# A change to a kernel

A Trainium2 kernel in raw Bass. Each change is traced through the code before it is run; then its result is given, and at the end why.

## The inputs

The reference program's inputs, by name, type and shape:

~~~text
x: float32 [64, 64, 256]
cond_1024: float32 [64, 256]
mask_Bx1x1xS_ff0: float32 [64, 1, 1, 64]
L0_cond_c_attn_w: float32 [256, 768]
L0_cond_c_attn_b: float32 [768]
L0_cond_c_proj_w: float32 [256, 256]
L0_cond_c_proj_b: float32 [256]
L0_cond_uk_w: float32 [256, 256]
L0_cond_uk_b: float32 [256]
L0_cond_uv_w: float32 [256, 256]
L0_cond_uv_b: float32 [256]
L0_attn_Wq: float32 [256, 256]
L0_attn_bq: float32 [256]
L0_attn_Wk: float32 [256, 256]
L0_attn_bk: float32 [256]
L0_attn_Wv: float32 [256, 256]
L0_attn_bv: float32 [256]
L0_attn_gamma: float32 [256]
L0_attn_beta: float32 [256]
L0_cond2_Wx: float32 [256, 1024]
L0_cond2_Wh: float32 [256, 1024]
L0_cond2_b: float32 [1024]
L0_ffn_w_gate: float32 [704, 256]
L0_ffn_w_up: float32 [704, 256]
L0_ffn_w_down: float32 [256, 704]
~~~

## The kernel

This version passes the check below. Parts that the changes do not touch are left out, as marked.

~~~python
from contextlib import ExitStack
import concourse.bass as bass
from concourse import mybir
from concourse.alu_op_type import AluOpType as ALU
F32 = mybir.dt.float32
F16 = mybir.dt.float16
BF16 = mybir.dt.bfloat16
ACT = mybir.ActivationFunctionType
AX = mybir.AxisListType
B = 64
S = 64
D = 256
# ... lines 13 to 16 left out
P = 128
C = D // P
NT = B * S // P
KEYS = S + 1
# ... lines 21 to 26 left out
BIASES = [("attn", 3 * D // P, 0), ("proj", C, 3 * D), ("bk", C, 4 * D), ("bv", C, 5 * D), ("lstm", GC, 6 * D)]
BIAS_C = sum(n for _, n, _ in BIASES)
W_A = 32.0
W_P = 32.0
W_L = 16.0
W_G = 8.0
W_D = 8.0
SCORE = W_A * W_A * HD ** 0.5
MASK_OUT = -10000.0
EPS_DENOM = 1e-6
EPS_LN = 1e-5
NUDGE = 1.0 - 2.0 ** -24
MAGIC = 2.0 ** 22
DRAM_IN = ["x", "cond_1024", "mask_Bx1x1xS_ff0", "L0_cond_c_attn_w", "L0_cond_c_attn_b",
# ... lines 41 to 47 stand in the diff
        self.loop, self.b, self.parity = loop, b, b % 2
    def number(self):
        return self.b if self.loop is None else self.loop * 2 + self.b
    def pair(self):
        return self.b // 2 if self.loop is None else self.loop + self.b // 2
    def count(self, nth=1, per=1, back=0):
        c = per * (self.b - back) + nth
        return c if self.loop is None else self.loop * (2 * per) + c
    def pair_count(self, back=0):
        c = 16 * (self.b // 2 - back + 1)
        return c if self.loop is None else self.loop * 16 + c
def after(eng, sem, value):
    if isinstance(value, int) and value <= 0:
        return
    eng.wait_ge(sem, value)
def pipeline(eng, depth, step, first=4):
    last = NT - 2
    def at(n):
        step([Tile(None, n - k) if 0 <= n - k < NT else None for k in range(depth)])
    for n in range(first):
        at(n)
    with eng.Fori(0, (last - first) // 2) as loop:
        for odd in range(2):
            step([Tile(loop, first + odd - k) for k in range(depth)])
    for n in range(last, NT + depth - 1):
# ... lines 73 to 80 left out
    def __init__(self, sb, name, n, room=None, small=None):
# ... lines 82 to 87 left out
    def round(self, dve, src, n, work, count, magnet_ready, ready_count, steps=range(1, STEPS + 1)):
# ... lines 89 to 95 left out
            4: lambda: dve.scalar_tensor_tensor(out=blocks(self.value, n), in0=src, scalar=NUDGE,
                                                in1=spread(self.inverse, n), op0=ALU.mult, op1=ALU.mult),
            5: lambda: dve.scalar_tensor_tensor(out=v, in0=mag, scalar=1.25 * MAGIC, in1=v, op0=ALU.max, op1=ALU.subtract),
            6: lambda: dve.scalar_tensor_tensor(out=v, in0=mag, scalar=1.25 * MAGIC, in1=v, op0=ALU.max, op1=ALU.subtract),
        }
        for k in steps:
            if k > 1:
                dve.wait_ge(work, count(k - 1))
            if k == self.SCALED + 1:
                dve.wait_ge(magnet_ready, ready_count)
            run[k]().then_inc(work, 1)
def build(nc, inp, out):
    with ExitStack() as ctx:
# ... lines 109 to 115 stand in the diff
        return ctx.enter_context(nc.semaphore(name))
    pair01 = ctx.enter_context(nc.psum_tensor("bank01", [P, 2 * 512], F32))
    bank2 = ctx.enter_context(nc.psum_tensor("bank2", [P, 512], F32))
    bank = [pair01[:, 0:512], pair01[:, 512:1024], bank2[:, :]]
    wide = ctx.enter_context(nc.psum_tensor("bank345", [P, 3 * 512], F32))
    bank += [wide[:, 512 * i:512 * i + 512] for i in range(3)]
    pair67 = ctx.enter_context(nc.psum_tensor("bank67", [P, 2 * 512], F32))
    bank += [pair67[:, 0:512], pair67[:, 512:1024]]
# ... lines 124 to 129 stand in the diff
    x1_steps = x1_dram.rearrange("(b s) d -> s b d", s=S)
    out_steps = out.rearrange("b s d -> s b d")
    bias_dram = nc.dram_tensor("bias_rows", (3, 3 * D + 3 * D + G4), BF16, kind="Internal").ap()
    vimg_dram = nc.dram_tensor("image_values", (B, 2 * H * SLOT), F16, kind="Internal").ap()
    ident = sb("ident", [P, P])
    ident16 = sb("ident16", [P, P], F16)
    head_mask = sb("head_mask", [P, P])
    head_col = sb("head_col", [P, P // HD])
    causal = sb("causal", [P, KEYS])
    ones_bf = sb("ones_bf", [96, P], BF16)
    neg_half = sb("neg_half", [P, 1])
    eps_ln = sb("eps_ln", [P, 1])
    x1T16 = [sb(f"x1T16_{i}", [P, C, B, S], F16) for i in range(2)]
# ... lines 143 to 150 left out
    lin16 = sb("lin16", [P, 2, C, 3 * D], F16)
    wx16 = sb("wx16", [P, 2, C, G4], F16)
    wh16 = sb("wh16", [P, 2, C, G4], F16)
    gu16 = sb("gu16", [P, 2, C, 2 * FF], F16)
    dn16 = sb("dn16", [P, 2, FFC, D], F16)
    img_wT = sb("img_wT", [P, C, 2 * D])
    img_b = sb("img_b", [B, 2 * D])
    cond_sb = sb("cond_sb", [B, D])
    condT = sb("condT", [P, C, B])
    img_rows = sb("img_rows", [B, 2 * D])
    kimg16 = sb("kimg16", [B, H, 4, HD], F16)
    vimg16 = sb("vimg16", [B, 2, H, SLOT], F16)
    kimgT = sb("kimgT", [P, H // 2, B], F16)
# ... lines 164 to 170 stand in the diff
    kT = sb("kT", [P, H // 2, 2, KEYS], F16)
    v16 = sb("v16", [KEYS, 2, 2, 2, H, SLOT], F16)
    mask_in = sb("mask_in", [P, 2, S])
    add_mask = sb("add_mask", [P, KEYS])
    prob = sb("prob", [P, H, KEYS])
    row_max = sb("row_max", [P, H])
    p16 = sb("p16", [P, 2, H, KEYS], F16)
    pT = sb("pT", [KEYS, 2, 2, 4, P], F16)
    o_rec = bank[5][:, 512 - H:512]
    o_sum = sb("o_sum", [P, H, HD])
    o_rows = sb("o_rows", [P, H, HD])
    onT16 = sb("onT16", [P, 2, D], F16)
    y_rows = sb("y_rows", [P, D])
# ... lines 184 to 201 left out
    sig = sb("sig", [P, 6 * B])
    tan_g = sb("tan_g", [P, 2 * B])
    cell = sb("cell", [P, 2 * B])
    fc = sb("fc", [P, 2 * B])
    ig = sb("ig", [P, 2 * B])
    warm = sb("warm", [P, 1])
    tan_c = [bank[e][:, 6 * B:8 * B] for e in range(2)]
    h_rows = sb("h_rows", [P, 2, 2, P])
    h16 = sb("h16", [P, 2, C, B], F16)
    fp4_x = Fp4(sb, "x", D, small=(bank[2][:, 0:D // BLK], bank[2][:, D // BLK:2 * D // BLK]))
    fp4_h = Fp4(sb, "h", FF, small=(wide[:, 2 * FF:2 * FF + FF // BLK], wide[:, 2 * FF + FF // BLK:2 * FF + 2 * FF // BLK]))
    xq = sb("xq", [P, D])
    xqT16 = sb("xqT16", [P, 2, D], F16)
    hqT16 = sb("hqT16", [P, 2, FFC, P], F16)
    ffn_room = sb("ffn_room", [P, 3 * FFC * D])
    at = 0
    ffn = []
    for n in (FF, FF, FF, FF, FFC * P, 2 * D, 2 * D):
        ffn.append(ffn_room[:, at:at + n])
        at += n
    gate_sig, silu, up_rows, hid, hq = ffn[0:5]
    x1_res, out_rows = [a.rearrange("p (q d) -> p q d", q=2) for a in ffn[5:7]]
    fp4_w = {k: Fp4(sb, f"w_{k}", FFC * D, (ffn_room[:, FFC * D * i:FFC * D * (i + 1)],
                                            hqT16[:, :, :, :].rearrange("p a k n -> p (a k n)").bitcast(BF16)))
# ... lines 226 to 232 stand in the diff
        rstd_ready z_ready zg_ready xb_ready x1_ready x1_ps x1T_hi x1T_lo x1_stored
        gates_ps sig_if sig_o tanh_g i_g cell_ready tanh_c h_ready h_hi h_lo
# ... lines 235 to 241 stand in the diff
    pT_sb = [sem(f"pT_sb{g}") for g in range(4)]
    x1_loaded = [sem(f"x1_loaded{i}") for i in range(2)]
    out_stored = [sem(f"out_stored{i}") for i in range(2)]
    w_loaded = {k: sem(f"w_loaded_{k}") for k in ("img_b",) +
                ("attn", "proj", "wx", "wh", "wq", "wk", "wv", "uk", "uv", "gate", "up", "down", "small", "cond", "bias_cols",
                 "bias")}
    block = ctx.enter_context(nc.Block())
    rows = lambda w: w.rearrange("(c p) n -> p c n", p=P)
    JOBS = ["attn", "uk", "uv", "proj", "wq", "wk", "wv"]
    prob_room = prob[:, :, :].rearrange("p h k -> p (h k)")
    raw_of = {"attn": x1T_room[0][:, 0:6 * D], "proj": x1T_room[0][:, 6 * D:8 * D],
              "wq": x1T_room[0][:, 8 * D:10 * D], "wk": x1T_room[0][:, 10 * D:12 * D],
              "wv": x1T_room[0][:, 12 * D:14 * D], "wx": x1T_room[1][:, 0:2 * G4], "wh": x1T_room[1][:, 2 * G4:4 * G4],
# ... lines 255 to 308 left out
    def unit_source(eng, k, u, i_ps):
        if i_ps is None:
# ... lines 311 to 314 left out
    def ffn_units(t4, place):
        return FFN_AT.get((t4.b, place), []) if t4 and t4.loop is None else []
    FFN_AT = {(NT - 2, "outer"): range(0, 2), (NT - 2, "heads"): range(2, 4), (NT - 1, "outer"): range(4, 6),
              (NT - 1, "ctx"): range(6, 8), (NT - 1, "mean"): range(8, 10), (NT - 1, "end"): range(10, 12)}
    SCALE_AT = {1: "down", 3: "gate", 5: "up"}
    parts3 = ((0, 0), (0, 1), (1, 0))
    def x1_part(eng, t, part):
        src = bank[2][:, D:2 * D].rearrange("p (c n) -> p c n", c=C)
        dst = [x1T16[i][:, :, bass.ds(t.number() * 2, 2), :].rearrange("p c b s -> p c (b s)") for i in range(part + 1)]
        if part == 0:
            last = eng.copy(dst[0], src)
# ... lines 326 to 328 left out
    def mask_count(t):
        c = 32 * (t.b // 2 + 1)
        return c if t.loop is None else t.loop * 32 + c
    def out_count(t):
        c = 32 * (t.b // 2)
        return c if t.loop is None else t.loop * 32 + c
    def probs_copy(eng, copy, t, g):
        eng.wait_ge(s["pT_ps"], t.count(g + 1, 4))
        after(eng, s["pv_ps"], t.count(g - 1, 4))
        copy(pT[:, g % 2, :, :, :].rearrange("k a r n -> k (a r n)"), bank[3 + g % 2].bitcast(F16)[0:KEYS, :])\
# ... lines 339 to 346 left out
    def _(sp):
# ... lines 348 to 353 left out
        sp.dma_start(cond_sb[:, :], cond).then_inc(w_loaded["cond"], 16)
        load_matrices("attn", "uk", "uv")
        at = 0
        for (name, n, _), b in zip(BIASES, (attn_b, proj_b, bk, bv, lstm_b)):
            sp.dma_start(bias_cols[:, at:at + n], b.rearrange("(p c) -> p c", c=n),
                         allow_slow_non_contiguous=True).then_inc(w_loaded["bias_cols"], 16)
            at += n
        load_matrices("proj", "wq", "wk", "wv")
        sp.dma_start(img_b[:, 0:D], uk_b.partition_broadcast(B)).then_inc(w_loaded["img_b"], 16)
        sp.dma_start(img_b[:, D:2 * D], uv_b.partition_broadcast(B)).then_inc(w_loaded["img_b"], 16)
        sp.wait_ge(s["bias_work"], 8)
        at = 0
        for name, n, row in BIASES:
# ... lines 367 to 373 stand in the diff
                     allow_slow_non_contiguous=True).then_inc(small, 16)
        sp.wait_ge(s["bias_stored"], 16 * len(BIASES))
        for i in range(3):
            sp.dma_start(bias_rows[32 * i:32 * i + 1, :], bias_dram[i:i + 1, 0:6 * D]).then_inc(w_loaded["bias"], 16)
            sp.dma_start(bias_bf["lstm"][32 * i:32 * i + 1, :, :, :],
                         bias_dram[i:i + 1, 6 * D:].rearrange("o (j h u) -> o h j u", j=4, h=2)).then_inc(w_loaded["bias"], 16)
        def late_loads():
            sp.dma_start(raw("down", C, FF), rows(w_down)).then_inc(w_loaded["down"], 16)
            sp.dma_start(raw("wx", C, G4), rows(lstm_wx)).then_inc(w_loaded["wx"], 16)
            sp.dma_start(raw("wh", C, G4), rows(lstm_wh)).then_inc(w_loaded["wh"], 16)
            sp.wait_ge(s["consts_dve"], 1)
            for k, w in (("gate", w_gate), ("up", w_up)):
                sp.dma_start(raw(k, FFC, D)[:, 0:FFC - 1, :],
                             w[0:P * (FFC - 1), :].rearrange("(c p) n -> p c n", p=P)).then_inc(w_loaded[k], 16)
                sp.dma_start(raw(k, FFC, D)[0:FFR, FFC - 1, :], w[P * (FFC - 1):FF, :]).then_inc(w_loaded[k], 16)
        def step(tiles):
# ... lines 390 to 398 stand in the diff
                    sp.dma_start(mask_in[64 * b:64 * b + 64, q, :], row.partition_broadcast(S)).then_inc(mask_loaded[q], 16)
                if t1.loop is None and t1.b == 0:
                    sp.wait_ge(s["vimg_ready"], 1)
                    sp.dma_start(vimg_dram, vimg16[:, :, :, :].rearrange("b t h c -> b (t h c)")).then_inc(s["vimg_stored"], 16)
                    sp.wait_ge(s["vimg_stored"], 16)
                after(sp, s["pv_ps"], t1.count(4, 4, back=2))
                sp.dma_start(v16[S:KEYS, q].rearrange("k b t h c -> k b (t h c)"),
                             vimg_dram[bass.ds(t1.number() * 2, 2), :].rearrange("(o b) n -> o b n", o=1))\
                    .then_inc(vimg_loaded[q], 16)
                if t1.loop is None and t1.b == 0:
                    late_loads()
            if t3:
                after(sp, s["xb_ready"], t3.count(back=1))
                sp.dma_start(x_res[:, :], x_tiles[t3.number()]).then_inc(xres_loaded, 16)
            if t5:
                sp.wait_ge(s["x1_ready"], t5.count())
                sp.dma_start(x1_tiles[t5.number()], x1_rows[:, :]).then_inc(s["x1_stored"], 16)
        pipeline(sp, 5, step, first=10)
        sp.wait_ge(s["x1_stored"], 16 * NT)
        def step(tiles):
            _, _, _, t = tiles
            if t:
                q = t.parity
                after(sp, s["out_ready"], t.count(back=2))
                if t.loop is None and t.b == 0:
                    sp.wait_ge(s["ffn_done"], len(ffn_plan))
                for e in range(2):
                    sp.dma_start(x1_res[64 * e:64 * e + 64, q, :], x1_steps[t.number() * 2 + e]).then_inc(x1_loaded[q], 16)
                after(sp, s["out_ready"], t.count())
                for e in range(2):
                    sp.dma_start(out_steps[t.number() * 2 + e], out_rows[64 * e:64 * e + 64, q, :]).then_inc(out_stored[q], 16)
        pipeline(sp, 4, step, first=6)
        for q in range(2):
            sp.wait_ge(out_stored[q], 16 * NT)
    @block.gpsimd
    def _(pool):
        pool.memset(ident[:, :], 0.0).then_inc(s["ident_zero"], 1)
        pool.wait_ge(s["ident_zero"], 1)
        pool.affine_select(out=ident[:, :], in_=ident[:, :], compare_op=ALU.not_equal, fill=1.0, base=0,
# ... lines 438 to 450 left out
        c = causal[0:S, 0:S]
        pool.affine_select(out=c, in_=c, compare_op=ALU.is_ge, fill=MASK_OUT * SCORE, base=0,
                           pattern=[[-1, S]], channel_multiplier=1).then_inc(s["ident_zero"], 1)
# ... lines 454 to 468 left out
        def step(tiles):
# ... lines 470 to 474 left out
            if t1:
                after(pool, s["scores_ps"], t1.count(2, 2, back=1))
                pool.tensor_copy(kT[:, :, :, S:KEYS].rearrange("p h b o -> p h (b o)"),
                                 kimgT[:, :, bass.ds(t1.number() * 2, 2)]).then_inc(s["kimg_in"], 1)
            if t5:
# ... lines 480 to 484 left out
                after(pool, s["x1_stored"], t5.count(per=16, nth=16, back=1))
                pool.tensor_tensor(x1_rows[:, :], zg_rows[:, :], xb_rows[:, :], ALU.add).then_inc(s["x1_ready"], 1)
            if t4:
                pool.wait_ge(xres_loaded, t4.count(per=16, nth=16))
                after(pool, s["x1_ready"], t4.count(back=1))
                pool.tensor_tensor(xb_rows[:, :], x_res[:, :], beta_sb[:, :], ALU.add).then_inc(s["xb_ready"], 1)
                if t4.loop is None and t4.b in SCALE_AT:
# ... lines 492 to 521 left out
    def _(pe):
        pe.wait_ge(s["consts_pool"], 1)
        pe.wait_ge(w_loaded["cond"], 16)
        for c in range(C):
            last = pe.transpose(bank[6][:, B * c:B * c + B], cond_sb[:, P * c:P * c + P], ident[0:B, 0:B])
        last.then_inc(s["cond_ps"], 1)
        ps_units = [p for p in plan if p[3] is not None]
        for k, u, i, i_ps in ps_units:
# ... lines 530 to 532 left out
            for dst, src in u[0](bank[SETUP_BANKS[i_ps % len(SETUP_BANKS)]]):
                p = src.shape[0]
                last = pe.transpose(dst, src, ident[0:p, 0:p])
            last.then_inc(s["w_ps"], 1)
            if k == "uv":
                pe.wait_ge(s["w_done"], i + 1)
                pe.wait_ge(s["img_work"], 1)
                for c in range(C):
                    last = pe.matmul(bank[7][0:B, :], condT[:, c, :], img_wT[:, c, :], start=c == 0, stop=c == C - 1)
                last.then_inc(s["img_ps"], 1)
            if k == "wv":
                pe.wait_ge(s["img_work"], 6)
                pe.wait_ge(s["consts_dve"], 2)
                k16 = kimg16[:, :, :, :].rearrange("b (g e) r d -> b g (e r d)", e=2)
                dst = bank[6].bitcast(F16)
                for g in range(H // 2):
                    last = pe.transpose(dst[:, B * g:B * g + B], k16[:, g, :], ident16[0:B, 0:B])
                last.then_inc(s["kimg_ps"], 1)
        def product(dst, lhs, rhs, first):
            for c in range(C):
                for a, b in parts3:
                    last = pe.matmul(dst, lhs(a, c), rhs(b, c), start=first and c == 0 and a == b,
                                     stop=c == C - 1 and (a, b) == parts3[-1], skip_group_check=True)
# ... lines 556 to 567 stand in the diff
                pe.wait_ge(s["consts_pool"], 2)
                pe.wait_ge(w_loaded["bias"], 16 * 6)
                pe.wait_ge(s["setup_done"], 1)
            after(pe, s["x1T_lo"], t.count(back=5))
            lhs = lambda a, c: xT16[:, a, P * c:P * c + P]
            for dst, lo, hi in ((bank[2], 0, 2 * D), (bank[1][:, 0:D], 2 * D, 3 * D)):
                if lo:
                    after(pe, s["o_added"], t.count(back=2))
                bias(dst, "attn", lo, hi)
                last = product(dst, lhs, lambda b, c: attn16[:, b, c, lo:hi], False)
# ... lines 578 to 583 stand in the diff
                    last = pe.transpose(dst.bitcast(F16)[:, P * g:P * g + P], rows[:, g0 + g, :], ident16[:, :])
                last.then_inc(s[done], 1)
        def scores_ready(t, e):
            if e == 0:
                pe.wait_ge(s["qT_sb"], t.count())
                pe.wait_ge(s["kT_sb"], t.count())
                pe.wait_ge(s["kimg_in"], t.count())
                pe.wait_ge(s["v_lo"], t.count())
            else:
                pe.wait_ge(s["masked"], t.count(1, 2))
        def scores(t, e):
            for g in range(4):
                for b in range(2):
# ... lines 597 to 613 left out
        def attend(t, g):
            pe.wait_ge(pT_sb[g], t.count())
            if g == 0:
                pe.wait_ge(s["v_lo"], t.count())
                pe.wait_ge(vimg_loaded[t.parity], t.pair_count())
                after(pe, s["o_norm"], t.count(back=1))
            for r in range(4):
# ... lines 621 to 623 left out
                for a, n in ((0, 2), (1, 1)):
                    for b in range(2):
                        q = slice(64 * b, 64 * b + 64)
                        out = dst[q, slot, 0:n, :]
                        last = pe.matmul(out if n == 2 else out[:, 0, :], pT[:, g % 2, a, r, q],
                                         v16[:, t.parity, b, 0:n, head, 0:HD + 1] if n == 2
                                         else v16[:, t.parity, b, 0, head, 0:HD + 1],
                                         start=a == 0, stop=True, skip_group_check=True)
            last.then_inc(s["pv_ps"], 1)
        def rows_transpose(t, dst, src, ready, done):
            pe.wait_ge(s[ready], t.count())
            for c in range(C):
                last = pe.transpose(dst[:, P * c:P * c + P], src[:, P * c:P * c + P], ident[:, :])
# ... lines 637 to 671 left out
        def ffn_transpose(t4, place):
            for i in ffn_units(t4, place):
                if i == 0:
                    pe.wait_ge(s["scaled_w"], len(FP4_JOBS))
                    pe.wait_ge(s["o_added"], NT)
                if i >= len(FFN_BANKS):
                    pe.wait_ge(s["ffn_done"], i - len(FFN_BANKS) + 1)
                for dst, src in ffn_plan[i][0](bank[FFN_BANKS[i % len(FFN_BANKS)]]):
                    p = src.shape[0]
                    last = pe.transpose(dst, src, ident[0:p, 0:p])
# ... lines 682 to 684 left out
        def lstm_bias(t, e):
            after(pe, s["h_lo"], t.count(e, 2))
            for h in range(2):
                pe.matmul(bank[e][B * h:B * h + B, :], ones_bf[:, 0:B], bias_bf["lstm"][:, h, :, :], start=True, stop=False,
                          skip_group_check=True)
        def lstm_products(t, e):
            at = t.number() * 2 + e
            for c in range(C):
                for m, a in parts3:
                    for h in range(2):
                        last = pe.matmul(bank[e][B * h:B * h + B, :], x1T16[m][:, c, :, at], half_cols(wx16, a, c, h),
                                         start=False, stop=True, skip_group_check=True)
            return last
        def lstm_state(t, e):
            for done, parts in (("h_hi", ((0, 0), (0, 1))), ("h_lo", ((1, 0),))):
                pe.wait_ge(s[done], t.count(e + 1, 2))
                for c in range(C):
                    for m, a in parts:
                        for h in range(2):
                            last = pe.matmul(bank[e][B * h:B * h + B, :], h16[:, m, c, :], half_cols(wh16, a, c, h),
                                             start=False, stop=True, skip_group_check=True)
# ... lines 706 to 713 stand in the diff
                qkv(t1)
            if t4:
                outer(t4)
                ffn_transpose(t4, "outer")
            if t2:
                probs_transpose(t2, 0)
                probs_transpose(t2, 1)
            if t1:
                qk_transpose(t1)
            if t4:
                linear_out(t4)
                for place in ("ctx", "mean"):
                    ffn_transpose(t4, place)
# ... lines 727 to 745 left out
            if t5:
                if not t4:
                    ffn_transpose(t5, "end")
                    pe.wait_ge(s["ffn_done"], max(i for i in range(len(ffn_plan)) if FFN_BANKS[i % len(FFN_BANKS)] == 0) + 1)
                    lstm_bias(Tile(None, 0), 0)
                    lstm_state(Tile(None, 0), 0)
# ... lines 752 to 779 left out
        def h_transpose(t, e):
            pe.wait_ge(s["h_ready"], t.count(e + 1, 2))
            pe.transpose(bank[e][:, 0:P], h_rows[:, t.parity, e, :], ident[:, :]).then_inc(s["hT_ps"], 1)
        def hq_transpose(t):
# ... lines 784 to 786 left out
            for k in range(FFC):
                last = pe.transpose(pair67[:, P * k:P * k + P], hq[:, P * k:P * k + P], ident[:, :])
# ... lines 789 to 797 left out
        pe.wait_ge(s["x1T_lo"], NT)
        pe.wait_ge(s["ffn_done"], len(ffn_plan))
        lstm_products(Tile(None, 0), 0).then_inc(s["gates_ps"], 1)
        def step(tiles):
            t1, t2, t3, t4 = tiles
            if t1 and not (t1.loop is None and t1.b == 0):
# ... lines 804 to 814 left out
            if t1 and t1.b < NT - 1:
                lstm_input(Tile(None, t1.b + 1), 0)
# ... lines 817 to 826 left out
        for n in range(NT + 3):
            step([Tile(None, n - k) if 0 <= n - k < NT else None for k in range(4)])
    @block.scalar
    def _(act):
        for k, u, i, i_ps in plan:
            src = unit_source(act, k, u, i_ps)
            if u[3] is None:
                continue
            act.activation(u[2], src, ACT.Copy, scale=u[4]).then_inc(s["w_hi"], 1)
        def split_hi(k, dst):
            loaded(act, k)
            act.activation(dst[:, 0], raw(k, C, G4), ACT.Copy).then_inc(s["split_hi"], 1)
        def magnet(k):
            act.wait_ge(s["quant_w"], FP4_JOBS.index(k) * Fp4.STEPS + Fp4.SCALED)
            fp4_w[k].magnitude(act, N_FP4[k]).then_inc(s["magnet_w"], 1)
        chores = {(0, 0): lambda: split_hi("wx", wx16), (1, 0): lambda: split_hi("wh", wh16), (1, 1): lambda: magnet("down"),
                  (4, 1): lambda: magnet("gate"), (7, 1): lambda: magnet("up")}
# ... lines 844 to 849 stand in the diff
                after(act, s[free], t.count(back=1))
            act.copy(dst, src).then_inc(s[done], 1)
        def exp(t, e):
            act.wait_ge(s["shifted"], t.count(e + 1, 2))
            r = slice(8 * e, 8 * e + 8)
            act.activation(prob[:, r, :], prob[:, r, :], ACT.Exp, scale=1.0 / SCORE).then_inc(s["probs"], 1)
        def probs_hi(t, e):
            r = slice(8 * e, 8 * e + 8)
            act.wait_ge(s["probs"], t.count(e + 1, 2))
            after(act, s["pT_ps"], t.count(2 * e + 2, 4, back=1))
            act.copy(p16[:, 0, r, :], prob[:, r, :]).then_inc(s["p_hi"], 1)
        def ffn_hi(t4, *places):
            for i in [i for place in places for i in ffn_units(t4, place)]:
                act.wait_ge(s["ffn_ps"], i + 1)
                _, ps, dst, _, factor = ffn_plan[i]
                act.activation(dst, ps(bank[FFN_BANKS[i % len(FFN_BANKS)]]), ACT.Copy, scale=factor).then_inc(s["ffn_hi"], 1)
        def step(tiles):
            t1, t2, t3, t4, t5 = tiles
            if t3:
                after(act, s["o_norm"], t3.count(back=1))
                act.wait_ge(s["pv_ps"], t3.count(4, 4))
                act.copy(o_sum[:, 0:O_SLOTS, :], o_ps5[:, :, 1, 0:HD])
# ... lines 872 to 879 stand in the diff
            if t4:
                act.wait_ge(s["q2_ps"], t4.count())
                after(act, s["ctx_ps"], t4.count(back=1))
                for m in range(C):
                    last = act.activation(q2T[:, m, :], bank[7][:, D + P * m:D + P * m + P], ACT.Relu,
                                          bias=bq_sb[:, m:m + 1], scale=1.0 / W_L)
                last.then_inc(s["q2_sb"], 1)
                act.wait_ge(s["kv2_ps"], t4.count())
                after(act, s["kv_ps"], t4.count(back=1))
                act.activation(k2[:, :], bank[6][:, 0:D], ACT.Relu, scale=1.0 / W_L).then_inc(s["k2_sb"], 1)
                act.activation(v2[:, :, 0:P], bank[6][:, D:2 * D].rearrange("p (c n) -> p c n", c=C), ACT.Copy,
                               scale=1.0 / W_L).then_inc(s["v2_sb"], 1)
            ffn_hi(t4, "outer")
# ... lines 893 to 895 left out
            if t1:
                hi(t1, qk16[:, :, 0, :], bank[2].rearrange("p (h d) -> p h d", d=HD), "qkv_ps", "qk_hi", "kT_ps")
            if t2:
                probs_hi(t2, 1)
            if t1:
                after(act, s["pv_ps"], t1.count(4, 4, back=2))
                for b in range(2):
                    last = act.copy(v16[0:S, t1.parity, b, 0, :, 0:HD],
                                    bank[1][64 * b:64 * b + 64, 0:D].rearrange("p (h d) -> p h d", d=HD))
                last.then_inc(s["v_hi"], 1)
            if t2:
                probs_copy(act, act.copy, t2, 0)
                probs_copy(act, act.copy, t2, 1)
            if t1:
                act.wait_ge(s["qT_ps"], t1.count())
                after(act, s["scores_ps"], t1.count(2, 2, back=1))
                act.copy(qT[:, :, :], bank[0].bitcast(F16).rearrange("p (g n) -> p g n", n=P)).then_inc(s["qT_sb"], 1)
            if t3:
# ... lines 914 to 919 stand in the diff
                after(act, s["yT_ps"], t3.count(back=1))
                act.activation(y_rows[:, :], bank[7][:, 0:D], ACT.Copy, scale=1.0 / W_P).then_inc(s["y_sb"], 1)
                hi(t3, yT16[:, 0, :], bank[6][:, D:2 * D], "yT_ps", "yT_hi", "kv2_ps")
            if t5:
                if not t4:
# ... lines 925 to 930 stand in the diff
            g = bank[e]
            act.wait_ge(s["gates_ps"], t.count(e + 1, 2))
            after(act, s["h_ready"], t.count(e, 2))
            act.activation(sig[:, 0:4 * B], g[:, 0:4 * B], ACT.Sigmoid).then_inc(s["sig_if"], 1)
            act.activation(tan_g[:, :], g[:, 6 * B:8 * B], ACT.Tanh).then_inc(s["tanh_g"], 1)
            act.activation(sig[:, 4 * B:6 * B], g[:, 4 * B:6 * B], ACT.Sigmoid).then_inc(s["sig_o"], 1)
        def lstm_tanh(t, e):
            act.wait_ge(s["cell_ready"], t.count(e + 1, 2))
            act.activation(tan_c[e], cell[:, :], ACT.Tanh).then_inc(s["tanh_c"], 1)
        def lstm_hi(t, e):
            act.wait_ge(s["hT_ps"], t.count(e + 1, 2))
            act.copy(h16[:, 0, :, :].rearrange("p c b -> p (c b)"), bank[e][:, 0:P]).then_inc(s["h_hi"], 1)
        def step(tiles):
# ... lines 944 to 962 left out
            if t4:
                act.wait_ge(s["hq_ps"], t4.count())
                after(act, s["down_ps"], t4.count(back=1))
                act.copy(hqT16[:, 0, :, :], pair67[:, 0:FFC * P].rearrange("p (k n) -> p k n", n=P))\
                    .then_inc(s["hqT_hi"], 1)
            if t2:
                act.wait_ge(s["xq_ps"], t2.count())
                after(act, s["up_ps"], t2.count(back=1))
                act.copy(by_chunk(xqT16[:, 0, :]), by_half(bank[2][:, D:2 * D])).then_inc(s["xqT_hi"], 1)
# ... lines 972 to 975 left out
    def _(dve):
# ... lines 977 to 984 left out
        dve.memset(add_mask[:, S:KEYS], 0.0)
# ... lines 986 to 990 left out
        dve.memset(v16[0:S, :, :, 0, :, HD:HD + 1], W_A)
        dve.wait_ge(s["consts_pool"], 1)
        dve.tensor_copy(ident16[:, :], ident[:, :]).then_inc(s["consts_dve"], 1)
        dve.wait_ge(s["consts_dve"], 2)
        dve.wait_ge(s["cond_ps"], 1)
        dve.tensor_copy(condT[:, :, :], bank[6][:, 0:C * B].rearrange("p (c b) -> p c b", c=C)).then_inc(s["img_work"], 1)
        dve.memset(vimg16[:, 0, :, HD:HD + 1], W_A)
        def image_rows():
# ... lines 999 to 1002 left out
            dve.tensor_tensor(img_rows[:, :], bank[7][0:B, :], img_b[:, :], ALU.add).then_inc(work, 1)
# ... lines 1004 to 1031 left out
        for k, u, i, i_ps in plan:
            src = unit_source(dve, k, u, i_ps)
            if u[3] is None:
# ... lines 1035 to 1042 left out
            if k == "wv":
                dve.wait_ge(s["kimg_ps"], 1)
                dve.tensor_copy(kimgT[:, :, :],
                                bank[6].bitcast(F16)[:, 0:H // 2 * B].rearrange("p (g b) -> p g b", b=B))
        dve.wait_ge(s["w_done"], len(plan))
        dve.wait_ge(s["consts_pool"], 2)
        dve.tensor_copy(causal[S:P, :], causal[0:S, :]).then_inc(s["v16_zero"], 1)
# ... lines 1050 to 1060 left out
        chores = {(0, 0): [lambda: weight_round("down", [1, 2, 3])],
                  (1, 0): [lambda: split_lo("wx", wx16, 1), lambda: weight_round("down", [4])],
                  (2, 0): [lambda: split_lo("wh", wh16, 2), lambda: weight_round("down", [5])],
                  (3, 0): [lambda: weight_round("down", [6]), lambda: weight_round("gate", [1])],
                  (4, 0): [lambda: weight_round("gate", [2, 3, 4])],
                  (5, 0): [lambda: weight_round("gate", [5, 6])],
                  (6, 0): [lambda: weight_round("up", [1, 2, 3])],
                  (7, 0): [lambda: weight_round("up", [4])],
                  (8, 0): [lambda: weight_round("up", [5, 6])]}
        def chore(t, half):
            if t and t.loop is None:
                for do in chores.get((t.b, half), []):
                    do()
# ... lines 1074 to 1079 stand in the diff
            dve.wait_ge(s["scores_ps"], t.count(e + 1, 2))
            after(dve, s["p_lo"], t.count(e + 1, 2, back=1))
            for side in range(2):
                at = 8 * e + 4 * side
                last = dve.tensor_tensor(prob[:, at:at + 4, :],
                                         bank[side][:, 0:4 * KEYS].rearrange("p (r k) -> p r k", k=KEYS),
                                         add_mask[:, None, :].to_broadcast([P, 4, KEYS]), ALU.add)
            last.then_inc(s["masked"], 1)
        def maxima(t, e):
            dve.wait_ge(s["masked"], t.count(e + 1, 2))
            after(dve, s["shifted"], t.count(e + 1, 2, back=1))
            dve.tensor_reduce(row_max[:, 8 * e:8 * e + 8], prob[:, 8 * e:8 * e + 8, :], AX.X, ALU.max)\
                .then_inc(s["max_ready"], 1)
        def ffn_lo(t4, place):
            for i in ffn_units(t4, place):
                dve.wait_ge(s["ffn_hi"], i + 1)
                _, ps, high, dst, factor = ffn_plan[i]
                lo_part(dve, dst, ps(bank[FFN_BANKS[i % len(FFN_BANKS)]]), factor, high).then_inc(s["ffn_done"], 1)
# ... lines 1098 to 1106 stand in the diff
                for h0, ps in ((0, o_ps5), (O_SLOTS, o_ps1)):
                    last = dve.reciprocal(o_rec[:, h0:h0 + ps.shape[1]], ps[:, :, 0, HD])
                last.then_inc(s["o_sums"], 1)
                for h0, ps in ((0, o_ps5), (O_SLOTS, o_ps1)):
                    r = slice(h0, h0 + ps.shape[1])
                    last = dve.tensor_tensor(o_sum[:, r, :], ps[:, :, 0, 0:HD], o_sum[:, r, :], ALU.add)
                last.then_inc(s["o_added"], 1)
            if t3:
                dve.wait_ge(s["o_sums"], t3.count())
                dve.wait_ge(s["o_added"], t3.count())
                after(dve, s["onT_ps"], t3.count(back=1))
                h = H // 2
                dve.tensor_tensor(o_rows[:, 0:h, :], o_sum[:, 0:h, :], o_rec[:, 0:h, None].to_broadcast([P, h, HD]), ALU.mult)
# ... lines 1120 to 1125 left out
            if t1:
                dve.wait_ge(s["qk_hi"], t1.count())
                heads = bank[2].rearrange("p (h d) -> p h d", d=HD)
                for h0, lo_at, hi_at in ((0, 2, 1), (H, 1, 2)):
                    r = slice(h0, h0 + H)
                    dve.tensor_tensor(qk16[:, r, lo_at, :], heads[:, r, :], qk16[:, r, 0, :], ALU.subtract)
                    dve.tensor_copy(qk16[:, r, hi_at, :], heads[:, r, :]).then_inc(s["qk_split"], 1)
# ... lines 1133 to 1146 left out
            if t1:
                dve.wait_ge(s["v_hi"], t1.count())
                for b in range(2):
                    last = dve.tensor_tensor(v16[0:S, t1.parity, b, 1, :, 0:HD],
                                             bank[1][64 * b:64 * b + 64, 0:D].rearrange("p (h d) -> p h d", d=HD),
                                             v16[0:S, t1.parity, b, 0, :, 0:HD], ALU.subtract)
                last.then_inc(s["v_lo"], 1)
            if t1:
                dve.wait_ge(mask_loaded[t1.parity], mask_count(t1))
                after(dve, s["masked"], t1.count(2, 2, back=1))
                dve.scalar_tensor_tensor(out=add_mask[:, 0:S], in0=mask_in[:, t1.parity, :], scalar=SCORE,
                                         in1=causal[:, 0:S], op0=ALU.mult, op1=ALU.add).then_inc(s["mask_ready"], 1)
# ... lines 1159 to 1162 left out
            if t1:
                dve.wait_ge(s["kT_ps"], t1.count())
                after(dve, s["scores_ps"], t1.count(2, 2, back=1))
                dve.tensor_copy(kT[:, :, :, 0:S], bank[2].bitcast(F16).rearrange("p (g b n) -> p g b n", b=2, n=S))\
                    .then_inc(s["kT_sb"], 1)
            if t4:
                dve.wait_ge(s["den_ready"], t4.count())
                dve.reciprocal(den_rec[:, :], den[:, :]).then_inc(s["den_inv"], 1)
                dve.wait_ge(s["den_inv"], t4.count())
                after(dve, s["resid"], t4.count(back=1))
                for m in range(C):
                    r = den_rec[:, 8 * m:8 * m + 8, None].to_broadcast([P, 8, HD])
                    last = dve.tensor_tensor(ctx_rows[:, P * m:P * m + P].rearrange("p (h d) -> p h d", d=HD),
                                             ctx_ps[:, m, 0:P].rearrange("p (h d) -> p h d", d=HD), r, ALU.mult)
                last.then_inc(s["ctx_div"], 1)
                ffn_lo(t4, "ctx")
            if t3:
                lo(t3, onT16[:, 1, :], bank[6][:, 0:D], onT16[:, 0, :], "onT_hi", "onT_lo")
            ffn_lo(t4, "heads")
            if t2:
# ... lines 1183 to 1188 stand in the diff
                dve.wait_ge(s["resid"], t4.count())
                dve.bn_stats(stats[:, :], res_rows[:, :]).then_inc(s["stats_ready"], 1)
                dve.wait_ge(s["stats_ready"], t4.count())
                after(dve, s["var_ready"], t4.count(back=1))
            if t1:
                maxima(t1, 0)
            if t4:
                dve.bn_aggr(mean_var[:, :], stats[:, :]).then_inc(s["mean_ready"], 1)
                ffn_lo(t4, "mean")
            if t3:
                lo(t3, yT16[:, 1, :], bank[6][:, D:2 * D], yT16[:, 0, :], "yT_hi", "yT_lo")
            if t1:
                masked(t1, 1)
            if t1:
                maxima(t1, 1)
            if t5:
                if not t4:
                    ffn_lo(t5, "end")
# ... lines 1207 to 1212 stand in the diff
            n = t.count(e + 1, 2)
            dve.wait_ge(s["sig_if"], n)
            dve.tensor_tensor(fc[:, :], sig[:, 2 * B:4 * B], cell[:, :], ALU.mult)
            dve.wait_ge(s["tanh_g"], n)
            dve.tensor_tensor(ig[:, :], sig[:, 0:2 * B], tan_g[:, :], ALU.mult).then_inc(s["i_g"], 1)
            dve.wait_ge(s["i_g"], n)
            dve.tensor_tensor(cell[:, :], fc[:, :], ig[:, :], ALU.add).then_inc(s["cell_ready"], 1)
        def lstm_h(t, e):
            n = t.count(e + 1, 2)
            dve.wait_ge(s["sig_o"], n)
            dve.wait_ge(s["tanh_c"], n)
            dve.tensor_tensor(h_rows[:, t.parity, e, :], sig[:, 4 * B:6 * B], tan_c[e], ALU.mult).then_inc(s["h_ready"], 1)
        def lstm_lo(t, e):
# ... lines 1226 to 1231 left out
        def quant_x(t, steps):
            fp4_x.round(dve, h_rows[:, t.parity, :, :].rearrange("p e u -> p (e u)"), D, s["quant_x"], lambda k: t.count(k, K), s["magnet_x"], t.count(), steps)
        def store_rows(t):
            q = t.parity
# ... lines 1236 to 1280 left out
                dve.wait_ge(s["hid_ready"], t3.count())
                after(dve, s["hq_ready"], t3.count(back=1))
                quant_h(t3, range(1, 4))
            if t2:
                dve.wait_ge(s["xqT_hi"], t2.count())
                dve.tensor_tensor(by_chunk(xqT16[:, 1, :]), by_half(bank[2][:, D:2 * D]), by_chunk(xqT16[:, 0, :]),
                                  ALU.subtract).then_inc(s["xqT_lo"], 1)
            if t3:
                quant_h(t3, [4])
        pipeline(dve, 5, step, first=6)
def kernel(**inputs):
    import numpy as np
    import concourse.bacc as bacc
# ... lines 1294 to 1299 stand in the diff
        args.append(nc.dram_tensor(f"in_{name}", a.shape, mybir.dt.from_np(a.dtype), kind="ExternalInput").ap())
    out = nc.dram_tensor("out", (B, S, D), F32, kind="ExternalOutput").ap()
    build(nc, args, out)
    return run_bass_kernel_spmd(nc, [arrays], core_ids=[0]).results[0]["out"]
~~~

## The check

Each version is built for the chip and then run in the instruction-level simulator with its race detector on. The run must end, and the outputs must be finite and agree with the reference within bounds. A version can fail by a data race, a semaphore race, a deadlock, NaN or inf, wrong values, a read of memory that it has not written, or a refusal by the build. The simulator fills memory that was never written with NaN and refuses most reads of bytes that still belong to an earlier tile.

## Change 1, to the kernel above

~~~diff
--- before.py
+++ after.py
@@ -41,7 +41,7 @@
            "L0_cond_c_proj_w", "L0_cond_c_proj_b", "L0_cond_uk_w", "L0_cond_uk_b", "L0_cond_uv_w",
            "L0_cond_uv_b", "L0_attn_Wq", "L0_attn_bq", "L0_attn_Wk", "L0_attn_bk", "L0_attn_Wv",
            "L0_attn_bv", "L0_attn_gamma", "L0_attn_beta", "L0_cond2_Wx", "L0_cond2_Wh",
-           "L0_cond2_b", "L0_ffn_w_gate", "L0_ffn_w_up", "L0_ffn_w_down"]
+           "L0_cond2_b", "L0_ffn_w_gate", "L0_ffn_w_up", "L0_ffn_w_down", "x_columns"]
 FP4_JOBS = ("down", "gate", "up")
 class Tile:
     def __init__(self, loop, b):
@@ -109,7 +109,7 @@
         program(nc, ctx, inp, out)
 def program(nc, ctx, inp, out):
     (x, cond, mask, attn_w, attn_b, proj_w, proj_b, uk_w, uk_b, uv_w, uv_b, wq, bq, wk, bk, wv, bv,
-     gamma, beta, lstm_wx, lstm_wh, lstm_b, w_gate, w_up, w_down) = inp
+     gamma, beta, lstm_wx, lstm_wh, lstm_b, w_gate, w_up, w_down, x_columns) = inp
     def sb(name, shape, dt=F32):
         return ctx.enter_context(nc.sbuf_tensor(name, shape, dt))
     def sem(name):
@@ -124,6 +124,7 @@
     o_ps5 = bank[5][:, 0:2 * (HD + 1) * O_SLOTS].rearrange("p (h m n) -> p h m n", m=2, n=HD + 1)
     o_ps1 = bank[1][:, 512 - 2 * (HD + 1) * (H - O_SLOTS):512].rearrange("p (h m n) -> p h m n", m=2, n=HD + 1)
     x_tiles = x.rearrange("b s d -> (b s) d").rearrange("(n p) d -> n p d", p=P)
+    x_cols_tiles = x_columns.rearrange("(c p) (n r) -> n p c r", p=P, r=P)
     mask_rows = mask.rearrange("b u v s -> b (u v s)")
     x1_dram = nc.dram_tensor("x1_rows", (B * S, D), F32, kind="Internal").ap()
     x1_tiles = x1_dram.rearrange("(n p) d -> n p d", p=P)
@@ -164,7 +165,7 @@
     gamma_sb = sb("gamma_sb", [P, D])
     beta_sb = sb("beta_sb", [P, D])
     bq_sb = sb("bq_sb", [P, C])
-    x_in = sb("x_in", [P, 2, D])
+    x_in = sb("x_in", [P, C, P])
     xT16 = sb("xT16", [P, 2, D], F16)
     qk16 = sb("qk16", [P, 2 * H, 4, HD], F16)
     qT = sb("qT", [P, H // 2, P], F16)
@@ -226,7 +227,7 @@
              for i, k in enumerate(FP4_JOBS)}
     names = """ident_zero v16_zero consts_pool consts_dve w_ps w_hi w_done bias_work bias_stored split_hi scaled_w ffn_ps ffn_hi ffn_done
         cond_ps img_ps img_work kimg_ps vimg_ready vimg_stored setup_done quant_w
-        xT_ps xT_hi xT_lo qkv_ps qk_hi qk_split v_hi v_lo qT_ps kT_ps qT_sb kT_sb kimg_in
+        xT_hi xT_lo qkv_ps qk_hi qk_split v_hi v_lo qT_ps kT_ps qT_sb kT_sb kimg_in
         mask_ready scores_ps masked max_ready shifted probs p_hi p_lo pT_ps pv_ps
         o_copied o_sums o_added o_norm onT_ps onT_hi onT_lo y_ps y_sb yT_ps yT_hi yT_lo q2_ps q2_sb kv2_ps k2_sb v2_sb
         kv_ps kv_masked ctx_ps den_ready den_inv ctx_div resid stats_ready mean_ready var_ready
@@ -235,7 +236,7 @@
         hT_ps magnet_w magnet_x magnet_h up_sb quant_x xq_ready xq_ps xqT_hi xqT_lo gate_ps up_ps gate_sig_ready gate_done hid_ready
         quant_h hq_ready hq_ps hqT_hi hqT_lo down_ps out_ready""".split()
     s = {name: sem(name) for name in names}
-    x_loaded = [sem(f"x_loaded{i}") for i in range(2)]
+    x_loaded = sem("x_loaded")
     mask_loaded = [sem(f"mask_loaded{i}") for i in range(2)]
     vimg_loaded = [sem(f"vimg_loaded{i}") for i in range(2)]
     xres_loaded = sem("xres_loaded")
@@ -367,7 +368,7 @@
             sp.dma_start(bias_dram[:, row:row + P * n].rearrange("i (p c) -> p i c", c=n),
                          bias_part[:, :, at:at + n], allow_slow_non_contiguous=True).then_inc(s["bias_stored"], 16)
             at += n
-        sp.dma_start(x_in[:, 0, :], x_tiles[0]).then_inc(x_loaded[0], 16)
+        sp.dma_start(x_in[:, :, :], x_cols_tiles[0]).then_inc(x_loaded, 16)
         sp.dma_start(gamma_sb[:, :], gamma.partition_broadcast(P)).then_inc(small, 16)
         sp.dma_start(beta_sb[:, :], beta.partition_broadcast(P)).then_inc(small, 16)
         sp.dma_start(bq_sb[:, :], bq.rearrange("(c p) -> p c", p=P),
@@ -390,9 +391,9 @@
             t1, _, t3, _, t5 = tiles
             if t1:
                 q = t1.parity
-                after(sp, s["xT_ps"], t1.count(back=2))
-                if t1.loop is not None or t1.b > 0:
-                    sp.dma_start(x_in[:, q, :], x_tiles[t1.number()]).then_inc(x_loaded[q], 16)
+                if t1.loop is not None or t1.b < NT - 1:
+                    sp.wait_ge(s["xT_lo"], t1.count())
+                    sp.dma_start(x_in[:, :, :], x_cols_tiles[t1.number() + 1]).then_inc(x_loaded, 16)
                 after(sp, s["mask_ready"], t1.count(back=2))
                 for b in range(2):
                     row = mask_rows[t1.number() * 2 + b]
@@ -556,12 +557,6 @@
             return last
         def bias(dst, name, lo, hi):
             pe.matmul(dst, ones_bf[:, :], bias_bf[name][:, lo:hi], start=True, stop=False, skip_group_check=True)
-        def x_transpose(t):
-            pe.wait_ge(x_loaded[t.parity], t.pair_count())
-            after(pe, s["masked"], t.count(2, 2, back=1))
-            for c in range(C):
-                last = pe.transpose(bank[0][:, P * c:P * c + P], x_in[:, t.parity, P * c:P * c + P], ident[:, :])
-            last.then_inc(s["xT_ps"], 1)
         def qkv(t):
             pe.wait_ge(s["xT_lo"], t.count())
             if t.loop is None and t.b == 0:
@@ -578,6 +573,7 @@
             last.then_inc(s["qkv_ps"], 1)
         def qk_transpose(t):
             rows = qk16[:, :, :, :].rearrange("p (g e) r d -> p g (e r d)", e=2)
+            after(pe, s["masked"], t.count(2, 2, back=1))
             for dst, g0, done in ((bank[0], 0, "qT_ps"), (bank[2], H // 2, "kT_ps")):
                 pe.wait_ge(s["qk_split"], t.count(2 if g0 else 1, 2))
                 for g in range(H // 2):
@@ -706,8 +702,6 @@
             return last
         def step(tiles):
             t1, t2, t3, t4, t5 = tiles
-            if t1:
-                x_transpose(t1)
             if t4:
                 linear_kv(t4)
             if t1:
@@ -844,6 +838,10 @@
         def chore(t, place):
             if t and t.loop is None and (t.b, place) in chores:
                 chores[t.b, place]()
+        def x_hi(t):
+            act.wait_ge(x_loaded, t.count(per=16, nth=16))
+            after(act, s["qkv_ps"], t.count(back=1))
+            act.copy(xT16[:, 0, :], x_in[:, :, :].rearrange("p c r -> p (c r)")).then_inc(s["xT_hi"], 1)
         def hi(t, dst, src, ready, done, free=None):
             act.wait_ge(s[ready], t.count())
             if free:
@@ -872,8 +870,6 @@
                 if t2:
                     act.wait_ge(s["masked"], t2.count(2, 2))
                 act.copy(o_sum[:, O_SLOTS:H, :], o_ps1[:, :, 1, 0:HD]).then_inc(s["o_copied"], 1)
-            if t1:
-                hi(t1, xT16[:, 0, :], bank[0][:, 0:D], "xT_ps", "xT_hi", "qkv_ps")
             if t2:
                 exp(t2, 0)
                 probs_hi(t2, 0)
@@ -914,6 +910,8 @@
                 hi(t3, onT16[:, 0, :], bank[6][:, 0:D], "onT_ps", "onT_hi", "y_ps")
             ffn_hi(t4, "heads", "ctx", "mean")
             chore(t1, 1)
+            if t1 and (t1.loop is not None or t1.b < NT - 1):
+                x_hi(Tile(t1.loop, t1.b + 1))
             if t3:
                 act.wait_ge(s["y_ps"], t3.count())
                 after(act, s["resid"], t3.count(back=1))
@@ -925,6 +923,7 @@
                     ffn_hi(t5, "end")
                 act.wait_ge(s["x1_ps"], t5.count())
                 x1_part(act, t5, 0)
+        x_hi(Tile(None, 0))
         pipeline(act, 5, step, first=10)
         act.activation(warm[:, :], eps_ln[:, :], ACT.Sigmoid)
         def lstm_gates(t, e):
@@ -1074,6 +1073,9 @@
         def lo(t, dst, src, high, ready, done):
             dve.wait_ge(s[ready], t.count())
             dve.tensor_tensor(dst, src, high, ALU.subtract).then_inc(s[done], 1)
+        def x_lo(t):
+            after(dve, s["qkv_ps"], t.count(back=1))
+            lo(t, xT16[:, 1, :], x_in[:, :, :].rearrange("p c r -> p (c r)"), xT16[:, 0, :], "xT_hi", "xT_lo")
         def masked(t, e):
             if e == 0:
                 dve.wait_ge(s["mask_ready"], t.count())
@@ -1098,9 +1100,6 @@
         def step(tiles):
             t1, t2, t3, t4, t5 = tiles
             ctx_ps = bank[7][:, 0:C * (P + P // HD)].rearrange("p (m n) -> p m n", m=C)
-            if t1:
-                after(dve, s["qkv_ps"], t1.count(back=1))
-                lo(t1, xT16[:, 1, :], bank[0][:, 0:D], xT16[:, 0, :], "xT_hi", "xT_lo")
             if t3:
                 dve.wait_ge(s["o_copied"], t3.count())
                 after(dve, s["o_norm"], t3.count(back=1))
@@ -1183,6 +1182,8 @@
                 probs_copy(dve, dve.tensor_copy, t2, 2)
             if t1:
                 masked(t1, 0)
+            if t1 and (t1.loop is not None or t1.b < NT - 1):
+                x_lo(Tile(t1.loop, t1.b + 1))
             if t2:
                 probs_copy(dve, dve.tensor_copy, t2, 3)
             if t4:
@@ -1207,6 +1208,7 @@
                 dve.wait_ge(s["x1T_hi"], t5.count())
                 x1_part(dve, t5, 1)
             chore(t1, 1)
+        x_lo(Tile(None, 0))
         pipeline(dve, 5, step, first=10)
         dve.memset(hq[:, FF:], 0.0)
         def lstm_cell(t, e):
@@ -1294,6 +1296,7 @@
     from concourse.bass_utils import run_bass_kernel_spmd
     nc = bacc.Bacc("TRN2", target_bir_lowering=False, num_devices=1)
     arrays, args = {}, []
+    inputs["x_columns"] = np.asarray(inputs["x"]).reshape(B * S, D).T
     for name in DRAM_IN:
         a = np.ascontiguousarray(inputs[name])
         arrays[f"in_{name}"] = a
~~~

### Trace

1. The hunks in order.
 - DRAM_IN, the `inp` unpacking: new input `x_columns`, the [D, B*S] transpose of x.
 - `x_cols_tiles`: view [n, p, c, r].
 - `x_in`: [P, 2, D] becomes [P, C, P]; two slots become one.
 - Semaphore `xT_ps` goes; `x_loaded` becomes a single one.
 - SP setup loads tile 0; SP step waits `xT_lo` and loads tile t1+1.
 - PE: `x_transpose` removed, with its waits on `x_loaded` and `masked`; the `masked` wait now opens `qk_transpose`; the call leaves `step`.
 - ACT: new `x_hi` (x_in to xT16[:,0]) after `chore(t1, 1)` for tile t1+1, and once before the pipeline; the old `hi` from bank 0 goes.
 - DVE: new `x_lo` between `masked(t1, 0)` and `probs_copy(..., 3)` for tile t1+1, and once before the pipeline; the old `lo` from bank 0 goes.
 - Host: `inputs["x_columns"]` is built.

2. Layout. `reshape(B * S, D).T` gives element [d, row]; `"(c p) (n r) -> n p c r"` puts feature 128c+p on partition p, at column r. The removed transposes wrote feature 128c+p of row r at `bank[0][:, P*c + r]`. `qkv` reads `xT16[:, a, P*c:P*c+P]`, the same arrangement. A tile DMA has 128 partitions and 512-byte runs. SBUF size of `x_in` falls from 2048 to 1024 bytes per partition. The ACT copy and DVE subtract take SBUF operands on partitions 0 to 127, which is legal.

3. Is the single `x_in` slot reused safely? Tile 0: SP load raises `x_loaded` to 16; `x_hi` waits `t.count(per=16, nth=16)` = 16; `x_lo` waits `xT_hi` 1 and raises `xT_lo` to 1. SP step 0 waits `xT_lo` 1, then loads tile 1 to reach 32. `x_hi` for tile 1 waits 32. First loop trip: b = 10, SP waits 11, loads `number() + 1` = 11; `x_hi(Tile(loop, 11))` waits 16*11+16 = 192, which is 12 loads, tiles 0 to 11. Tile 30 is loaded at tile 29's step (loop trip 9, b = 11, number 29). Tile 31 is loaded at static tile 30; tile 31 issues none. Since tile n+1's load follows `xT_lo` n, only one load is in flight on the semaphore. This closes both the overwrite and the semaphore question.

4. Is `xT16` overwritten while `qkv` reads it? `x_hi` and `x_lo` for tile t+1 both have `after(..., s["qkv_ps"], t.count(back=1))`, meaning qkv of tile t is complete. Tile 0 has value 0 and no earlier reader. PE waits `xT_lo`, which follows `xT_hi`. Ordered.

5. Deadlock between ACT and DVE? In step m DVE's `x_lo(m+1)` needs ACT's `x_hi(m+1)`. Just before it, ACT does `hi(t3, onT16...)`, which DVE already needed through `lo(t3, onT16...)` ahead of `x_lo`. Then comes `chore(t1, 1)`: `magnet` waits `quant_w` from DVE chores (.,0). Every line of the DVE step from `x_lo` to its end is printed, and only `chore(t1, 1)` is there, so chores (.,0) are issued before `x_lo`. For `ffn_hi`, the units belong to t4 = 30 or 31, where t1 is None. No cycle shows.

6. Deadlock through SP? SP step m first waits `xT_lo` m+1, made in DVE step m-1, which needs x_in(m), loaded at the start of SP step m-1. That start needs SP step m-2 complete, whose `x1_ready` belongs to tile m-6. The old version had the same skew for mask loads. At step 0, `xT_lo` 1 comes from the pre-pipeline calls and needs no step-0 DMA in the printed lines. The DVE setup at 1050-1060 is left out.

7. The waits removed with `x_transpose`. It waited `masked` (2,2, back=1) at the head of PE's step, before `qkv`. Everything PE issued later in the step inherited that wait. Now only `qk_transpose` onward has it. Between the two lie `linear_kv`, `qkv`, `outer` and `probs_transpose`. `masked(t-1, 1)` reads `bank[side][:, 0:4 * KEYS]`, columns 0 to 259 of banks 0 and 1. `qkv(t)` writes `bank[1][:, 0:D]`, columns 0 to 255. These overlap. What now orders the write after the read?

8. Candidates in `qkv(t)`: `pe.wait_ge(s["xT_lo"], t.count())`, `after(pe, s["x1T_lo"], t.count(back=5))`, and `after(pe, s["o_added"], t.count(back=2))` before the bank 1 part.
 - `xT_lo` for tile t now comes from DVE step t-1, issued after `masked(t-1, 0)` and before `masked(t-1, 1)`. It says nothing about the latter. In the old code it came from DVE step t, after it.
 - `o_added` for tile t-2 comes from DVE step t (t3 = t-2). Before that, DVE in step t-1 ran `maxima(t-1, 1)`, which waits `masked` for (t-1, 1). So for t >= 2 this does cover bank 1: at t = 2 the value is 1; in the middle, t = 12 waits 11; at t = 31 it waits 30.
 - At t = 1 the value is 1*(1-2)+1 = 0, and `after` returns with no wait. `x1T_lo` has value -3, also skipped.

9. Tile 1 by hand. DVE step 0: `masked(0,0)`, `x_lo(1)` (`xT_lo` = 2), `maxima(0,0)`, then `masked(0,1)` waits `scores_ps` 2 and reads banks 0 and 1. PE step 0 ends its scores for tile 0, with `scores_ready(t, 1)` asking only for `masked` 1. PE step 1: t4 is None, so `qkv(1)` is first; `xT_lo` >= 2 is already met; it writes bank 2, then bank 1 with `bias(..., start=True)`. `masked(0,1)` is ordered after `scores(0,1)` but not before this write. The `masked` >= 2 wait stands only in `qk_transpose(1)`, later in PE's stream. The PE step lines 727-745 are left out; no printed wait there closes this.

10. Consequence by hardware rules: the Trainium skill's PSUM page says a TensorE write and a VectorE read on the same bank and quadrant at once is a collision that nothing arbitrates; banks must be semaphore-guarded. The overlap is also in the same bytes, so V of tile 1 could replace scores of tile 0. The six 512-column products into bank 2 delay the bank 1 write, but delay is not order.

11. The other banks. Bank 0's next PE writer in the printed steps is `qk_transpose`, guarded by the moved wait. Bank 2 is not read by `masked`; its K transposes were copied before `kT_sb`, which the scores waited for. Bank 1's V reads finish before `v_lo`, which the scores waited for.

12. Weighing. The single x_in slot, counts, layout and progress hold. The fault met first is the unordered pair `masked(0, 1)` reading bank 1 and `qkv(1)` writing it, present in the unrolled first trips. The race detector should report a data race; wrong values would come only afterwards. The remaining doubt is an unseen PE wait at the end of step 0.

Verdict before the run: it fails with a data race (chance of passing: 12 in 100).

### Result

The version failed with a data race.

~~~text
PsumBankConflict: PSUM bank conflict (core 0): DVE READ(bank01) and the earlier PE WRITE(bank01) both use PSUM bank 1, partitions 0-31, and nothing orders them: the earlier instruction is PE instruction #108 and engine DVE is only synchronized with PE instructions through #94.
Prior Instruction I-1108 :  PE Matmult out=[dt.float32@bank01_set+512:[[1024, 128], [1, 256]]] in=[dt.float16@attn16_set+1280:[[3072, 128], [1, 256]], dt.float16@xT16_set+384:[[512, 128], [1, 128]]] start_tensor_calc=False stop_tensor_calc=True tile_size=(128, 128) tile_position=(0, 0)  update:S[qkv_ps]++1
Current Instruction I-9288 : DVE TensorTensor out=[dt.float32@prob_set+780:[[1040, 128], [1, 260]]] in=[dt.float32@bank01_set+512:[[1024, 128], [1, 260]], dt.float32@add_mask_set:[[65, 128], [0, 4], [1, 65]]] op=AluOpType.add  update:S[masked]++1
~~~

## Trying a fix

Step 9 found this fault: I-1108, PE #108, is the last bank 1 product of `qkv(1)`, and I-9288 is `masked(0, 1)`, synchronized with PE only through #94. The bank 1 write needs the `masked` wait; one in `qk_transpose` comes too late.

~~~diff
--- before.py
+++ after.py
@@ -568,4 +568,5 @@
             for dst, lo, hi in ((bank[2], 0, 2 * D), (bank[1][:, 0:D], 2 * D, 3 * D)):
                 if lo:
+                    after(pe, s["masked"], t.count(2, 2, back=1))
                     after(pe, s["o_added"], t.count(back=2))
                 bias(dst, "attn", lo, hi)
~~~

For tile 1 the wait asks `masked` for 2, which `masked(0, 1)` supplies, so the bank 1 bias matmul follows both reads. Tile 0 asks for 0 and skips. Progress should hold: the removed `x_transpose` made the same wait earlier in PE's step, and `x_lo` needs only `qkv_ps` of the preceding tile. The remaining risk is in `linear_kv`, which now runs before the wait; PE's wait on `yT_lo` likely covers its banks. Chance of passing: 88 in 100.

The patched version passed the check.

The pass confirms that the `masked` wait before the bank 1 bias cures the fault; nothing was run on a chip. No legal overlap is lost, and the wait left in `qk_transpose` is now redundant. `x_lo` does not need "only `qkv_ps`": its `lo` also waits for `xT_hi`. Naming `qkv(1)` rests on code order, not on the message, and the `yT_lo` wait is a guess at left-out lines.

## Why change 1 failed

The PSUM page of the Trainium skill gives the deciding rule: two engines on one bank and quadrant must be ordered. Before the change, the `masked` wait in `x_transpose` stood ahead of `qkv` in PE's program order and protected every bank 1 write of `qkv`. On a chip an overlap raises `PSUM_COLLISION`, and an early write replaces the scores; not run there.

The trace in hindsight. Steps 7 to 9 decided it, and they hold. Recounted, the counts hold: 192 for tile 11, `o_added` values 1, 11 and 30, and -3 for `x1T_lo`.

Step 9's "PE step 0 ends its scores for tile 0" and step 12's doubt about an unseen PE wait rested on left-out lines. The message settles the doubt, since nothing orders the pair. The patched version keeps the single `x_in` slot and the moved `x_hi` and `x_lo`, so steps 3 to 6 agree with a run. No second fault showed.

To carry over. When a block at the head of an engine's step is removed and a producer moves one step earlier, list every wait that left with the block and check each PSUM bank or SBUF buffer written before the wait's new place, at the first tiles too, where a back=2 count is still 0.
